# A change to a kernel

A Trainium2 kernel in raw Bass. Each change is traced through the code before it is run; then its result is given, and at the end why.

## The inputs

From the reference program:

~~~python
kernel_name = 'mk_hybrid_d1_jaxref_r8_1a0f43'
~~~

The reference program's inputs, by name, type and shape:

~~~text
L0_attn_a_x: float32 [2, 1024, 256]
L0_attn_a_Wq: float32 [256, 256]
L0_attn_a_Wk: float32 [256, 256]
L0_attn_a_Wv: float32 [256, 256]
L0_attn_a_Wo: float32 [256, 256]
L0_attn_b_attn_norm_w: float32 [256]
L0_attn_b_Wq: float32 [256, 256]
L0_attn_b_Wk: float32 [256, 256]
L0_attn_b_Wv: float32 [256, 256]
L0_attn_b_conv_q: float32 [256, 4]
L0_attn_b_conv_k: float32 [256, 4]
L0_attn_b_conv_v: float32 [256, 4]
L0_attn_b_Wbeta: float32 [32, 256]
L0_attn_b_out_norm_w: float32 [256]
L0_attn_b_Wout: float32 [256, 256]
L0_attn_b_mlp_norm_w: float32 [256]
L0_attn_b_Wgate: float32 [704, 256]
L0_attn_b_Wup: float32 [704, 256]
L0_attn_b_Wdown: float32 [256, 704]
L0_ffn_w_up_q: int32 [1024, 256]
L0_ffn_w_up_scale: float32 [1024, 4]
L0_ffn_b_up: float32 [1024]
L0_ffn_w_up_lora_a: float32 [256, 16]
L0_ffn_w_up_lora_b: float32 [16, 1024]
L0_ffn_w_down_q: int32 [256, 1024]
L0_ffn_w_down_scale: float32 [256, 16]
L0_ffn_b_down: float32 [256]
L0_ffn_w_down_lora_a: float32 [1024, 16]
L0_ffn_w_down_lora_b: float32 [16, 256]
~~~

## The kernel

This version passes the check below. Parts that the changes do not touch are left out, as marked.

~~~python
import concourse.bass as bass
from concourse import mybir
from contextlib import ExitStack
F32 = mybir.dt.float32
BF16 = mybir.dt.bfloat16
I32 = mybir.dt.int32
ACT = mybir.ActivationFunctionType
ALU = mybir.AluOpType
AX = mybir.AxisListType
B, T, D = 2, 1024, 256
H, DK = 32, 8
W = 128
NB = T // W
BT = B * W
KT = D // 128
HH = D // 128
HPH = H // HH
# ... lines 18 to 24 left out
C = 4
NC_ = W // C
VH = 2
VR = DK // VH
PAIRS_K = [(i, j) for j in range(C - 1) for i in range(j + 1, C)]
KV = DK + VR
PAIRS_Q = [(i, j) for i in range(C) for j in range(i + 1)]
NPK, NPQ = len(PAIRS_K), len(PAIRS_Q)
# ... lines 33 to 42 left out
VE = DK + 1
# ... lines 44 to 54 stand in the diff
    with ExitStack() as ctx:
        def sb(name, shape, dt=F32):
            return ctx.enter_context(nc.sbuf_tensor(name, shape, dt))
        def sem(name):
            return ctx.enter_context(nc.semaphore(name))
# ... lines 60 to 65 left out
        ident = sb("ident", [128, 128])
        ones = sb("ones", [128, 128])
# ... lines 68 to 73 stand in the diff
        eps = sb("eps", [128, 6])
        wqkv_a = sb("wqkv_a", [128, KT, 3 * D])
        wo_a = sb("wo_a", [128, KT, D])
# ... lines 77 to 88 left out
        tok = sb("tok", [128, B, D])
        feat = sb("feat", [128, KT, B, W])
        tok_c = sb("tok_c", [128, B, D])
# ... lines 92 to 95 left out
        rstd = sb("rstd", [128, B])
# ... lines 97 to 101 left out
        rstd_c = sb("rstd_c", [128, B])
# ... lines 103 to 107 left out
        z_c = sb("z_c", [128, B, D])
        hid = sb("hid", [128, FT, BT])
        hid_c = sb("hid_c", [128, HALF, BT])
# ... lines 111 to 124 stand in the diff
        tri_mask_f = probs[:, 0, 0:2 * W]
# ... lines 126 to 140 left out
        first = lane_buf[:].rearrange("p (c v i k) -> p c v i k", v=VR, i=C, k=DK + 1)
# ... lines 142 to 149 left out
        bank = [ctx.enter_context(nc.psum_tensor(f"bank{i}", [128, 512], F32)) for i in range(8)]
# ... lines 151 to 166 left out
        vstep = sem("vstep")
# ... lines 168 to 177 left out
        tok_ready = sem("tok_ready")
        turned = sem("turned")
        feat_ready = sem("feat_ready")
# ... lines 181 to 186 stand in the diff
        pieces_out = sem("pieces_out")
        stacks_in = [sem(f"stacks_in{r}") for r in range(RING)]
        pad_in = sem("pad_in")
        stack_init = sem("stack_init")
        sq_rstd = sem("sq_rstd")
        scores1 = sem("scores1")
        max_done = sem("max_done")
        mpieces_ready = sem("mpieces_ready")
        m_turned = sem("m_turned")
        m_copied = sem("m_copied")
        m_in = [sem(f"m_in{r}") for r in range(RING)]
# ... lines 198 to 239 left out
        y_ready = sem("y_ready")
        xy_ready = sem("xy_ready")
        var_c_ready = sem("var_c_ready")
        rstd_c_ready = sem("rstd_c_ready")
        tok_c_ready = sem("tok_c_ready")
# ... lines 245 to 259 left out
        N_UNITS = B * H // 2
# ... lines 261 to 289 left out
        def terms_of(engine, cs, steps=range(C)):
            qc = q_l[:].rearrange("p k (c i) -> p i c k", i=C)
            n_c = cs.stop - cs.start
            for i in steps:
                for v in range(VR):
                    engine.tensor_tensor(out_terms[:, v, :, i, 0:DK], state[:, cs, v, :, C], qc[:, i, cs, :], ALU.mult)
                last = engine.tensor_tensor(
                    out_terms[:, :, :, i, DK:DK + C],
                    mm_[:, i, :, cs].rearrange("p j (o c) -> p o c j", o=1).broadcast_to([128, VR, n_c, C]),
                    u_l[:, cs].rearrange("p c v j -> p v c j"), ALU.mult)
            return last
        def slot(n, g):
            return (n * NG + g) % RING
        def turns(n, g):
            return (n * NG + g) // RING + 1
        @block.sync
        def _(sp):
# ... lines 307 to 322 left out
                        "(h d) t -> d h t", d=DK)).then_inc(stacks_in[r], 16)
            def load_pad(n, r):
                sp.dma_start(k_stack[PADROW:PADROW + 1, r],
                             a["pad_row"][:, n * W:(n + 2) * W].rearrange("a (o t) -> a o t", o=1)
                             .broadcast_to([1, HPH, 2 * W])).then_inc(pad_in, 16)
            def next_stacks(n, g):
                sp.wait_ge(scores2, (n * NG + g - RING + 1) * UPG)
                load_stacks(n, g)
                if n == 1 and g < RING:
                    load_pad(1, slot(n, g))
            def pieces_to_dram(n):
                sp.wait_ge(piece3, n * 2 + 2)
# ... lines 335 to 342 left out
            def load_max(n, g):
                sp.wait_ge(m_copied, n * NG + g + 1)
                for j in range(3):
                    sp.dma_start(q_stack[MROW + j:MROW + j + 1, slot(n, g)], m_rows[j * HPH:(j + 1) * HPH, g % 2, :]
                                 ).then_inc(m_in[slot(n, g)], 16)
# ... lines 348 to 355 left out
            def to_lanes_dma(n, after_c):
# ... lines 357 to 366 left out
                for src, dst in ((lane_q, q_l), (lane_k, k_l)):
                    sp.dma_start(dst[:].rearrange("p k t -> p (k t)"),
                                 src.rearrange("b hh (h o d) t -> (b hh h) o (d t)", o=1, d=DK)
                                 .broadcast_to([B * H, VH, DK * W])).then_inc(lanes_in, 16)
                sp.dma_start(v_l[:].rearrange("p k t -> p (k t)"),
                             lane_v.rearrange("b hh (h v) t -> (b hh h) (v t)", v=VR)).then_inc(lanes_in, 16)
            def body(t, scan=True, following=True, front=True):
# ... lines 374 to 380 stand in the diff
                    next_stacks(t + 2, 0)
                if following:
# ... lines 383 to 395 stand in the diff
                if t + 3 < NB:
                    load_x(t + 3)
                if scan:
# ... lines 399 to 420 left out
            for g in range(RING):
                load_stacks(0, g)
# ... lines 423 to 430 stand in the diff
            body(NB - 2, front=False)
            body(NB - 1, following=False, front=False)
            sp.wait_ge(out_stored, 16 * NB + 16)
        @block.gpsimd
        def _(pool):
# ... lines 436 to 442 left out
            pool.memset(state[:, NC_], 0.0).then_inc(zeroed, 1)
            pool.sem_clear(gstep)
            steps = 0
            def done(ins):
                nonlocal steps
                steps += 1
                ins.then_inc(gstep, 1)
                pool.wait_ge(gstep, steps)
# ... lines 451 to 498 left out
        def _(act):
# ... lines 500 to 515 left out
            def done(ins):
                nonlocal steps
                steps += 1
                ins.then_inc(astep, 1)
                act.wait_ge(astep, steps)
# ... lines 521 to 529 left out
            def norm_a(n, k):
                act.wait_ge(vars_ready, n * 2 + k)
                rsqrt(rstd[:], mv[:, :, 1], lnv[:], 0, 1.0).then_inc(rstd_ready, 1)
            def turn_a(n, k):
                act.wait_ge(turned, n * 3 + k)
                act.copy(feat[:].rearrange("p k b t -> p (k b t)"), bank[0][:]).then_inc(feat_ready, 1)
            def turn_c(n, k):
                act.wait_ge(turned_c, n * 2 + k)
                act.copy(feat_c[:].rearrange("p k b t -> p (k b t)"), bank[7][:]).then_inc(feat_c_ready, 1)
            def hold(n):
# ... lines 540 to 542 left out
                act.copy(x2_c[:], x2[:]).then_inc(held, 1)
            def piece_first(n, s, after_p):
                act.wait_ge(qkv_done, n * 3 + s + 1)
                if after_p and s == 0:
# ... lines 547 to 556 stand in the diff
                    last = act.copy(v_ext[:, b, 1, :, 0:DK],
                                    bank[6][:, b * D:(b + 1) * D].rearrange("p (h d) -> p h d", d=DK))
# ... lines 559 to 564 stand in the diff
                act.activation(probs[:, u % 2], score_bank[u % 2][:], ACT.Exp,
                               scale=float(DK) ** -0.5).then_inc(exp_done, 1)
            def out_rows(n, g):
                act.wait_ge(pv_done, n * NG + g + 1)
                if g:
                    act.wait_ge(o_turned, n * NG + g)
                act.copy(o_rows, bank[5][:]).then_inc(o_copied, 1)
            def attention(n, after_c, front):
                for u in range(N_UNITS):
# ... lines 574 to 576 left out
                    if front:
                        if u == NEXT_AT["rstd"]:
                            norm_next(n + 1)
                        if u == NEXT_AT["turn"]:
                            turn_next(n + 1)
                        if u == NEXT_AT["queries"]:
# ... lines 583 to 601 stand in the diff
                norm_a(n, 1)
                turn_a(n, 2)
# ... lines 604 to 608 left out
            def norms_z(n):
                norm_a(n, 2)
                act.wait_ge(z_ready, n + 1)
# ... lines 612 to 617 stand in the diff
            def raw_of(n, s):
                act.wait_ge(projb_done, n * 4 + s + 2)
                for hh in range(HH):
                    last = act.copy(raw[:, s, hh, :, TAPS - 1:],
                                    bank[1 + s][:, hh * BT:(hh + 1) * BT].rearrange("p (b t) -> p b t", b=B))
                last.then_inc(raw_ready, 1)
            def silu_twice(n, s):
# ... lines 625 to 627 left out
                if s < 2:
                    act.wait_ge(silu_ready, n * 3 + s + 1)
                    act.activation(sqk[:, s], conv[:, s], ACT.Square).then_inc(sq_ready, 1)
            def l2_norms(n):
                for s in range(2):
# ... lines 633 to 635 left out
                    act.activation(sqk[:, s], sqk[:, s], ACT.Exp, scale=-0.5).then_inc(rn_ready, 1)
            def pairs_out(n):
                act.wait_ge(pairs_done, n + 1)
                act.copy(pair_l.rearrange("p a c -> p (a c)"), bank[3][:]).then_inc(pairs_copied, 1)
# ... lines 640 to 645 left out
            def y_norm(n):
                act.wait_ge(y_ready, n + 1)
# ... lines 648 to 653 stand in the diff
                if i >= 2:
                    act.wait_ge(act_ready, n * IT + i - 1)
                act.activation(gate[0:m, i % 2], bank[6 + i % 2][0:m, 0:BT], ACT.Silu).then_inc(gate_ready, 1)
            def norm_c(n):
                act.wait_ge(var_c_ready, n + 1)
                rsqrt(rstd_c[:], mv_c[:, :, 1], lnv_c[:], 0, 1.0).then_inc(rstd_c_ready, 1)
# ... lines 660 to 666 left out
            def body(t, scan=True, following=True, front=True):
# ... lines 668 to 670 left out
                if scan and not following:
                    hold(t)
                if following:
# ... lines 674 to 691 stand in the diff
                    silu_twice(n, 0)
                if scan:
# ... lines 694 to 713 left out
                act.sem_clear(astep)
# ... lines 715 to 740 stand in the diff
            steps = 0
            def mark(ins):
                nonlocal steps
                steps += 1
                ins.then_inc(vstep, 1)
                return steps
            def done(ins):
                dve.wait_ge(vstep, mark(ins))
# ... lines 749 to 766 left out
            def norm_next_vars(n):
                dve.wait_ge(x_loaded, n * 16 + 16)
# ... lines 769 to 781 stand in the diff
                dve.tensor_reduce(mx[:, g, 2 * v:2 * v + 2],
# ... lines 783 to 789 stand in the diff
                dve.wait_ge(vstep, before)
                if step == 1:
                    return mark(dve.scalar_tensor_tensor(out=nm, in0=mx[:, g], scalar=-1.0, in1=mpieces[:, g, 0],
# ... lines 793 to 795 left out
                dve.tensor_tensor(mpieces[:, g, 2], nm, mpieces[:, g, 1], ALU.subtract).then_inc(mpieces_ready, 1)
                return None
            def max_pieces(n, g):
                before = None
                for step in range(4):
                    before = max_piece(n, g, step, before)
# ... lines 802 to 816 left out
            def first_apply(n):
                subtract_scale(x1, tok, mv, rstd, rstd_ready, n * 2 + 1).then_inc(tok_ready, 1)
            def second_residual(n, after_c):
                dve.wait_ge(ffn_done, n + 1)
                dve.wait_ge(x1b_ready, n + 1)
                if after_c:
                    dve.wait_ge(held, n)
                done(dve.tensor_tensor(flat(x2), bank[3][:], flat(x1), ALU.add))
                dve.nop().then_inc(x_used, 1)
# ... lines 826 to 836 stand in the diff
# ... lines 837 to 861 left out
            def products(n, hh):
# ... lines 863 to 866 left out
                at = 0
# ... lines 868 to 898 left out
            def til_column(n, j):
                m = C - 1 - j
                at = PAIRS_K.index((j + 1, j))
# ... lines 902 to 910 left out
            def between(n, at, before, front):
                if at in PIECES_AT:
                    dn, g, step = PIECES_AT[at]
                    if front or not dn:
                        before = max_piece(n + dn, g, step, before)
                if at in MAX_AT:
                    dn, u = MAX_AT[at]
                    if front or not dn:
                        max_unit(n + dn, u)
                if at in OUT_AT:
                    out_scale(n, OUT_AT[at])
                what = FRONT_AT.get(at) if front else None
                if what == "vars":
# ... lines 924 to 935 stand in the diff
# ... lines 936 to 939 left out
                for c in range(lo, hi):
                    at = mark(dve.tensor_tensor(
# ... lines 942 to 946 left out
                    dve.wait_ge(vstep, at)
                    at = mark(dve.tensor_reduce(u_l[:, c], first[:, c], AX.X, ALU.add))
# ... lines 949 to 951 left out
                    at = mark(dve.tensor_tensor(
# ... lines 953 to 957 left out
                    dve.wait_ge(vstep, at)
                    at = mark(dve.tensor_reduce(state[:, c + 1, :, :, C], state[:, c], AX.X, ALU.add))
                    if following:
                        other = between(n + 1, 4 * c + 3, other, front)
                    dve.wait_ge(vstep, at)
# ... lines 963 to 965 left out
# ... lines 966 to 976 stand in the diff
                dve.wait_ge(oss_done, n + 1)
                for hh in range(HH):
                    last = dve.scalar_tensor_tensor(out=o_n[:, hh].rearrange("p b t -> p (b t)"),
                                                    in0=o_t[:, hh].rearrange("p b t -> p (b t)"), scalar=-1.0,
                                                    in1=rs_o[:], op0=ALU.mult, op1=ALU.mult)
                last.then_inc(on_ready, 1)
            def y_of(n):
# ... lines 984 to 995 stand in the diff
                if i == HALF:
                    dve.wait_ge(mlp_half, n + 1)
                dve.tensor_tensor(hid_c[0:m, i % HALF], bank[6 + i % 2][0:m, BT:2 * BT], gate[0:m, i % 2],
                                  ALU.mult).then_inc(act_ready, 1)
# ... lines 1000 to 1006 left out
            def third_apply(n):
                subtract_scale(z_c, tok_c, mv_c, rstd_c, rstd_c_ready, n * 2 + 2).then_inc(tok_c_ready, 1)
# ... lines 1009 to 1014 left out
            def body(t, has_scan=True, following=True, front=True):
# ... lines 1016 to 1020 left out
                else:
                    other = None
# ... lines 1023 to 1035 stand in the diff
                if following:
                    first_residual(n)
                if has_scan:
                    scan(t, CUTS[1], CUTS[2], False, False)
                if following:
# ... lines 1041 to 1070 stand in the diff
                    act_of(t, 3)
                if has_scan:
# ... lines 1073 to 1092 left out
                dve.sem_clear(vstep)
            dve.nop().then_inc(x_used, 1)
# ... lines 1095 to 1104 stand in the diff
            dve.tensor_scalar(q_stack[:], q_stack[:], stack_cols[:, 0:1], None, ALU.add).then_inc(stack_init, 1)
            done(dve.memset(k_stack[:], 0.0))
# ... lines 1107 to 1114 left out
            dve.scalar_tensor_tensor(out=w_dn[:].rearrange("p k n -> p (k n)"), in0=q_dn, scalar=-7.5,
                                     in1=s_dn, op0=ALU.add, op1=ALU.mult).then_inc(dequantised, 1)
# ... lines 1117 to 1126 left out
            for k in range(KT):
# ... lines 1128 to 1137 stand in the diff
                body(t)
            body(NB - 2, front=False)
            body(NB - 1, following=False, front=False)
        @block.tensor
        def _(pe):
            f = feat[:].rearrange("p k b t -> p k (b t)")
            fc = feat_c[:].rearrange("p k b t -> p k (b t)")
            def turn(src, dst_bank):
                for k in range(KT):
                    for b in range(B):
                        at = (k * B + b) * W
                        last = pe.transpose(dst_bank[:, at:at + W], src[:, b, k * 128:(k + 1) * 128], ident[:])
                return last
            def turn_a(n, k):
                pe.wait_ge(tok_ready, n * 3 + k)
                turn(tok, bank[0]).then_inc(turned, 1)
                pe.wait_ge(feat_ready, n * 3 + k)
# ... lines 1155 to 1166 left out
            def to_tokens_c(w, tiles, final):
                for b in range(B):
                    for k, m in tiles:
                        last = pe.matmul(bank[5][:, b * D:(b + 1) * D], hid_c[0:m, k % HALF, b * W:(b + 1) * W],
                                         w[0:m, k, :], start=(b == 0 and k == 0), stop=(k == final),
                                         skip_group_check=True)
                return last
            def queries_keys(n, s):
                if s == 0:
                    pe.wait_ge(feat_next, n + 1)
                for hh in range(HH):
                    for k in range(KT):
                        last = pe.matmul(bank[6 + s][:, hh * BT:(hh + 1) * BT],
# ... lines 1180 to 1185 stand in the diff
                                     wqkv_a[:, k, 2 * D:3 * D], start=(k == 0), stop=(k == KT - 1))
                if b == B - 1:
                    last.then_inc(qkv_done, 1)
            def scores_max(n, u):
                g, v = divmod(u, UPG)
                r = slot(n, g)
                if v == 0:
                    pe.wait_ge(stacks_in[r], turns(n, g) * 16 * STACK_DMAS)
                    if n == 0:
# ... lines 1195 to 1201 stand in the diff
                pb = bank[1 + u % 2][:, 0:2 * SPAN]
                edges = pb.rearrange("p (h k) -> p h k", h=2)
                for e in range(2):
                    pe.matmul(edges[:, :, e * W:e * W + SUB], identb[:],
                              edge_mask[:, e * SUB:(e + 1) * SUB].rearrange("p (o s) -> p o s", o=1)
                              .broadcast_to([128, 2, SUB]), start=(e == 0), stop=False, skip_group_check=True)
                for hp in range(2):
                    for s in range(W // SUB):
                        last = pe.matmul(pb[s * SUB:(s + 1) * SUB, hp * SPAN:(hp + 1) * SPAN],
                                         q_stack[:, r, 2 * v + hp, s * SUB:(s + 1) * SUB],
                                         k_stack[:, r, 2 * v + hp, s * SUB:s * SUB + SPAN],
                                         start=False, stop=True, skip_group_check=True)
                last.then_inc(scores1, 1)
            def turn_max(n, g):
# ... lines 1216 to 1223 stand in the diff
                g, v = divmod(u, UPG)
                r = slot(n, g)
                if u == 0 and n:
                    pe.wait_ge(pairs_copied, n)
                if v == 0:
                    pe.wait_ge(m_in[r], turns(n, g) * 48)
                if u >= 2 or n:
                    pe.wait_ge(exp_done, n * N_UNITS + u - 1)
# ... lines 1232 to 1234 left out
                for hp in range(2):
                    for kb in range(2):
                        at = (hp * 2 + kb) * W
                        last = pe.matmul(pb[:, at:at + W], k_stack[:, r, 2 * v + hp, kb * W:(kb + 1) * W],
                                         q_stack[:, r, 2 * v + hp, :], start=False, stop=True,
                                         skip_group_check=True)
# ... lines 1241 to 1255 left out
            def turn_out(n, g):
                pe.wait_ge(o_copied, n * NG + g + 1)
                if g:
                    pe.wait_ge(o_scaled, n * NG + g)
                for j in range(4):
# ... lines 1261 to 1267 stand in the diff
                    if dn == 0 or dn == 1 and front:
                        scores_max(n + dn, v)
                    if u < N_UNITS:
                        scores(n, u)
                    if front:
                        if u == NEXT_AT["turn"]:
                            turn_next(n + 1)
                        if u == NEXT_AT["queries"]:
# ... lines 1276 to 1288 stand in the diff
                        values(n, u - 1)
# ... lines 1290 to 1301 stand in the diff
                    pe.wait_ge(max_done, (n + 1) * N_UNITS + 2 * UPG)
                to_tokens(bank[1], f, wo_a, [(k, 128) for k in range(KT)]).then_inc(wo_done, 1)
# ... lines 1304 to 1306 left out
            def ffn_up(n, lo, hi, front):
# ... lines 1308 to 1310 left out
                for i in range(lo, hi):
                    if i >= 2:
                        pe.wait_ge(hid_ready, n * FT + i - 1)
                    for k in range(KT):
                        last = pe.matmul(bank[1 + i % 2][:, 0:BT], w_up[:, k, i * 128:(i + 1) * 128],
                                         f[:, k], start=(k == 0), stop=(k == KT - 1))
                    last.then_inc(hid_done, 1)
# ... lines 1318 to 1331 stand in the diff
                                             wqkv_b[:, k, s * D + hh * 128:s * D + (hh + 1) * 128],
                                             f[:, k], start=(k == 0), stop=(k == KT - 1))
                    last.then_inc(projb_done, 1)
            def square_sums(n):
                for s in range(2):
                    pe.wait_ge(raw_ready, n * 3 + s + 1)
                    pe.wait_ge(sq_ready, n * 2 + s + 1)
                    pe.matmul(bank[1 + s][:], head_sum[:], sqk[:, s], start=True, stop=True).then_inc(ss_done, 1)
# ... lines 1340 to 1348 left out
            def output_sums(n, front):
# ... lines 1350 to 1356 stand in the diff
                last.then_inc(oss_done, 1)
            def output_product(n):
                pe.wait_ge(on_ready, n + 1)
                pe.wait_ge(ors_ready, n + 1)
                to_tokens(bank[6], o_n.rearrange("p k b t -> p k (b t)"), wout_b,
                          [(k, 128) for k in range(KT)]).then_inc(wout_done, 1)
            def gate_up(n, i):
                m = inner[i][1]
                if i == 0:
                    pe.wait_ge(feat_c_ready, n * 2 + 1)
                    pe.wait_ge(y_ready, n + 1)
# ... lines 1368 to 1398 left out
            def body(t, scan=True, following=True, front=True):
                n = t + 1
                if following:
                    attention(n, scan, front)
# ... lines 1403 to 1415 stand in the diff
                        gate_up(t, i)
# ... lines 1417 to 1429 left out
            pe.wait_ge(early_in, 16 * (len(early) + 1))
# ... lines 1431 to 1437 stand in the diff
            pe.wait_ge(lora_in, 64)
            for k in range(KT):
# ... lines 1440 to 1446 left out
            pe.wait_ge(lora_added, FT // 2)
# ... lines 1448 to 1457 stand in the diff
            body(NB - 2, front=False)
            body(NB - 1, following=False, front=False)
# ... lines 1460 to 1519 left out
~~~

## The check

Each version is built for the chip and then run in the instruction-level simulator with its race detector on. The run must end, and the outputs must be finite and agree with the reference within bounds. A version can fail by a data race, a semaphore race, a deadlock, NaN or inf, wrong values, a read of memory that it has not written, or a refusal by the build. The simulator fills memory that was never written with NaN and refuses most reads of bytes that still belong to an earlier tile.

## Change 1, to the kernel above

~~~diff
--- before.py
+++ after.py
@@ -44,11 +44,11 @@
 RING = 3
 STEP = 3
 AHEAD = 3
-PASS1 = [(0, s) for s in range(8)] + [(0, s) for s in range(12, 20)] + [(1, s) for s in range(20, 32)]
-LEFT = 4
+PASS1 = [(0, s) for s in range(13, 21)] + [(1, s) for s in range(24, 32)]
+DONE_EARLY = 3
 HOLD_AT = 10
-NEXT_AT = {"rstd": 3, "turn": 6, "queries": 8, "keys": 9, "second": 12}
-MAX_TURN_AT = {2: 11, 3: 21}
+NEXT_AT = {"rstd": 3, "turn": 6, "queries": 8, "keys": 9, "second": 11, "third": 13}
+TURN_AT = 22
 UPG = HPH // 2
 NG = B * HH
 def layer_program(nc, a):
@@ -68,6 +68,7 @@
         head_sum = sb("head_sum", [128, 128])
         to_lanes = sb("to_lanes", [128, B * HH, 128])
         identb = sb("identb", [128, 128], BF16)
+        nidentb = sb("nidentb", [128, 128], BF16)
         edge_mask = sb("edge_mask", [128, 2 * SUB], BF16)
         tri_mask = sb("tri_mask", [128, 2 * W], BF16)
         stack_cols = sb("stack_cols", [128, 2])
@@ -111,14 +112,13 @@
         sqk = sb("sqk", [128, 2, HH * BT])
         conv = sb("conv", [128, 3, HH * BT])
         pieces = conv[:].bitcast(BF16).rearrange("p s (a t) -> p (s a) t", a=2).rearrange("p (s j) t -> p s j t", s=2)
-        rest = sqk
         x_next = hid[:, 0:B, :]
         tok_next = sqk[:, 0].rearrange("p (b d) -> p b d", b=B)
         q_stack = sb("q_stack", [128, RING, HPH, W], BF16)
         k_stack = sb("k_stack", [128, RING, HPH, 2 * W], BF16)
         v_ext = sb("v_ext", [128, B, 2, H, VE])
         mx = sb("mx", [128, NG, HPH])
-        nmx = sb("nmx", [128, NG, HPH])
+        nmx = sb("nmx", [128, HPH])
         mpieces = sb("mpieces", [128, NG, 3, HPH], BF16)
         m_rows = sb("m_rows", [3 * HPH, 2, W], BF16)
         probs = sb("probs", [128, 2, 2 * 2 * W])
@@ -181,6 +181,8 @@
         qkv_done = sem("qkv_done")
         piece1 = sem("piece1")
         rest1 = sem("rest1")
+        rest2 = sem("rest2")
+        nident_ready = sem("nident_ready")
         piece2 = sem("piece2")
         piece3 = sem("piece3")
         v_done = sem("v_done")
@@ -374,7 +376,6 @@
                 n = t + 1
                 if following:
                     next_stacks(n, 3)
-                    load_max(n, 2)
                 if front:
                     pieces_to_dram(t + 2)
                     sp.wait_ge(pieces_out, (t + 2) * 144 + 144)
@@ -383,13 +384,14 @@
                     load_max(n, 3)
                 if front:
                     next_stacks(t + 2, 1)
+                    next_stacks(t + 2, 2)
                     load_max(t + 2, 0)
-                    next_stacks(t + 2, 2)
                     load_max(t + 2, 1)
                 if scan:
                     outputs_out(t)
                     outputs_in(t)
                 if front:
+                    load_max(t + 2, 2)
                     load_residual(t + 2)
                 if following:
                     to_lanes_dma(n, scan)
@@ -423,8 +425,8 @@
                 load_pad(0, g)
             sp.wait_ge(tok_next_ready, 1)
             load_x(1)
-            load_max(0, 0)
-            load_max(0, 1)
+            for g in range(DONE_EARLY):
+                load_max(0, g)
             body(-1, scan=False)
             for t in range(NB - 2):
                 body(t)
@@ -547,10 +549,12 @@
                     act.wait_ge(lanes_out, (n - 1) * 96)
                     act.wait_ge(prod_ready, (n - 1) * HH)
                 act.copy(pieces[:, s, 0], bank[6 + s][:]).then_inc(piece1, 1)
-            def piece_second(n):
-                for s in range(2):
-                    act.wait_ge(rest1, n * 2 + s + 1)
-                    act.copy(pieces[:, s, 1], rest[:, s]).then_inc(piece2, 1)
+            def piece_second(n, s):
+                act.wait_ge(rest1, n * 2 + s + 1)
+                act.copy(pieces[:, s, 1], bank[6 + s][:]).then_inc(piece2, 1)
+            def piece_third(n, s):
+                act.wait_ge(rest2, n * 2 + s + 1)
+                act.copy(pieces[:, s, 2], bank[6 + s][:]).then_inc(piece3, 1)
             def values_out(n):
                 act.wait_ge(qkv_done, n * 3 + 3)
                 for b in range(B):
@@ -559,6 +563,8 @@
                 last.then_inc(v_done, 1)
             def max_rows(n, g):
                 act.wait_ge(m_turned, n * NG + g + 1)
+                if n * NG + g >= 2:
+                    act.wait_ge(m_in[slot(n, g - 2)], turns(n, g - 2) * 48)
                 act.copy(m_rows[:, g % 2], max_bank[0:3 * HPH, 0:W]).then_inc(m_copied, 1)
             def exp_of(n, u):
                 act.wait_ge(scores2, n * N_UNITS + u + 1)
@@ -583,19 +589,20 @@
                             piece_first(n + 1, 0, after_c)
                         if u == NEXT_AT["keys"]:
                             piece_first(n + 1, 1, after_c)
-                        if u == NEXT_AT["second"]:
-                            piece_second(n + 1)
-                    for g in (2, 3):
-                        if u == MAX_TURN_AT[g] + 1:
-                            max_rows(n, g)
+                        for s in range(2):
+                            if u == NEXT_AT["second"] + s:
+                                piece_second(n + 1, s)
+                            if u == NEXT_AT["third"] + s:
+                                piece_third(n + 1, s)
+                    if u == TURN_AT:
+                        max_rows(n, 3)
                     if u and u % UPG == 0:
                         out_rows(n, u // UPG - 1)
-                if front:
-                    max_rows(n + 1, 0)
                 out_rows(n, NG - 1)
                 done(act.copy(v_ext[:, :, 0, :, 0:DK], v_ext[:, :, 1, :, 0:DK]))
                 turn_a(n, 1)
                 if front:
+                    max_rows(n + 1, 0)
                     values_out(n + 1)
                     max_rows(n + 1, 1)
             def ffn_start(n):
@@ -612,6 +619,10 @@
                 for b in range(B):
                     done(act.activation(sq[:], z[:, b], ACT.Square, accum_out=lnv[:, b:b + 1]))
                 rsqrt(rstd[:], lnv[:], lnt[:], 1, 1.0 / D).then_inc(sq_rstd, 1)
+                act.wait_ge(sq_rstd, n + 1)
+                for b in range(B):
+                    last = act.activation(tok[:, b], z[:, b], ACT.Copy, scale=rstd[:, b:b + 1])
+                last.then_inc(tok_ready, 1)
             def beta_exp_of(n):
                 act.wait_ge(projb_done, n * 4 + 1)
                 act.activation(beta_l[:], bank[4][:, 0:W], ACT.Exp, scale=-1.0).then_inc(beta_exp, 1)
@@ -648,6 +659,10 @@
                 for b in range(B):
                     done(act.activation(sq[:], z_c[:, b], ACT.Square, accum_out=lnv_c[:, b:b + 1]))
                 rsqrt(rstd_c[:], lnv_c[:], lnt_c[:], 1, 1.0 / D).then_inc(rstd_c_ready, 1)
+                act.wait_ge(rstd_c_ready, n * 2 + 1)
+                for b in range(B):
+                    last = act.activation(tok_c[:, b], z_c[:, b], ACT.Copy, scale=rstd_c[:, b:b + 1])
+                last.then_inc(tok_c_ready, 1)
             def gate_of(n, i):
                 m = inner[i][1]
                 act.wait_ge(gu_done, n * IT + i + 1)
@@ -674,18 +689,20 @@
                     attention(n, scan, front)
                     ffn_start(n)
                     ffn(n, 0, FT)
+                if following:
+                    norms_z(n)
+                    turn_a(n, 3)
+                    beta_exp_of(n)
+                    raw_of(n, 0)
+                    raw_of(n, 1)
+                if front:
+                    max_rows(t + 2, 2)
+                if following:
+                    raw_of(n, 2)
                 if scan:
                     output_squares(t)
                     output_rstd(t)
-                if following:
-                    norms_z(n)
-                    turn_a(n, 3)
-                    beta_exp_of(n)
-                if scan:
                     y_norm(t)
-                if following:
-                    for s in range(3):
-                        raw_of(n, s)
                 if scan:
                     turn_c(t, 1)
                 if following:
@@ -715,26 +732,27 @@
             act.wait_ge(early_in, 16 * (len(early) + 1))
             norm_next(0)
             turn_next(0)
-            piece_first(0, 0, False)
-            piece_first(0, 1, False)
+            for s in range(2):
+                piece_first(0, s, False)
+            for s in range(2):
+                piece_second(0, s)
+            for s in range(2):
+                piece_third(0, s)
             act.wait_ge(zeroed, 6)
             values_out(0)
-            piece_second(0)
             act.wait_ge(weights_in, 16 * (len(plain) + IT))
-            max_rows(0, 0)
-            max_rows(0, 1)
+            for g in range(DONE_EARLY):
+                max_rows(0, g)
             act.sem_clear(astep)
             body(-1, scan=False)
             for t in range(NB - 2):
                 body(t)
             body(NB - 2, front=False)
             body(NB - 1, following=False, front=False)
-        MAX_AT = {4 * AHEAD + STEP * s + STEP - 1: (dn, (2 * UPG + at) % N_UNITS) for at, (dn, s) in enumerate(PASS1)}
-        PIECES_AT = {4 * AHEAD + STEP * s + k: (dn, g, k) for dn, g, s in ((0, 2, 8), (0, 3, 20), (1, 0, 28))
-                     for k in range(4)}
+        MAX_AT = {4 * AHEAD + STEP * s + STEP - 1: (dn, (DONE_EARLY * UPG + at) % N_UNITS) for at, (dn, s) in enumerate(PASS1)}
+        PIECES_AT = {4 * AHEAD + STEP * 21 + k: (0, 3, k) for k in range(4)}
         OUT_AT = {4 * AHEAD + STEP * s + 1: g for g, s in enumerate((11, 19, 27))}
-        FRONT_AT = {4 * AHEAD + STEP * s: what for s, what in ((1, "vars"), (3, "apply"), (9, "queries"), (10, "keys"),
-                                                               (13, "second"))}
+        FRONT_AT = {4 * AHEAD + STEP * s: what for s, what in ((1, "vars"), (3, "apply"))}
         CUTS = (4 * AHEAD + STEP * N_UNITS) // 4, 28, 29, NC_
         @block.vector
         def _(dve):
@@ -769,13 +787,6 @@
                 variance(x_next, stats, mv, vars_next)
             def norm_next_apply(n):
                 subtract_scale(x_next, tok_next, mv, rstd, rstd_next, n + 1).then_inc(tok_next_ready, 1)
-            def rest_first(n, s):
-                dve.wait_ge(piece1, n * 2 + s + 1)
-                dve.tensor_tensor(rest[:, s], bank[6 + s][:], pieces[:, s, 0], ALU.subtract).then_inc(rest1, 1)
-            def rests_second(n):
-                for s in range(2):
-                    dve.wait_ge(piece2, n * 2 + s + 1)
-                    dve.tensor_tensor(pieces[:, s, 2], rest[:, s], pieces[:, s, 1], ALU.subtract).then_inc(piece3, 1)
             def max_unit(n, u):
                 g, v = divmod(u, UPG)
                 dve.wait_ge(scores1, n * N_UNITS + u + 1)
@@ -783,7 +794,7 @@
                                   bank[1 + u % 2][:, 0:2 * SPAN].rearrange("p (h k) -> p h k", h=2),
                                   AX.X, ALU.max).then_inc(max_done, 1)
             def max_piece(n, g, step, before):
-                nm = nmx[:, g]
+                nm = nmx[:]
                 if step == 0:
                     dve.wait_ge(max_done, n * N_UNITS + (g + 1) * UPG)
                     return mark(dve.tensor_scalar(mpieces[:, g, 0], mx[:, g], -1.0, None, ALU.mult))
@@ -826,11 +837,6 @@
                 variance(x2, stats, mv, vars_ready)
             def z_of(n):
                 subtract_scale(x2, z, mv, rstd, rstd_ready, n * 2 + 2).then_inc(z_ready, 1)
-            def z_tok(n):
-                dve.wait_ge(sq_rstd, n + 1)
-                for b in range(B):
-                    last = dve.tensor_scalar(tok[:, b], z[:, b], rstd[:, b:b + 1], None, ALU.mult)
-                last.then_inc(tok_ready, 1)
             def convolve(n, s, front):
                 dve.wait_ge(raw_ready, n * 3 + s + 1)
                 if front and s == 0:
@@ -924,12 +930,6 @@
                     norm_next_vars(n + 1)
                 if what == "apply":
                     norm_next_apply(n + 1)
-                if what == "queries":
-                    rest_first(n + 1, 0)
-                if what == "keys":
-                    rest_first(n + 1, 1)
-                if what == "second":
-                    rests_second(n + 1)
                 return before
             def scan(n, lo, hi, following, front):
                 kc = k_l[:].rearrange("p k (c i) -> p c k i", i=C)
@@ -966,11 +966,13 @@
             def reduce_terms(half):
                 cs = slice(half * NC_ // 2, (half + 1) * NC_ // 2)
                 return dve.tensor_reduce(o_l[:, :, cs], out_terms, AX.X, ALU.add)
-            def half_outputs(n):
+            def first_outputs(n):
                 dve.wait_ge(terms_ready, n + 1)
                 dve.wait_ge(pairs_kept, n + 1)
                 done(reduce_terms(0))
-                done(terms_of(dve, slice(NC_ // 2, NC_)))
+                return mark(terms_of(dve, slice(NC_ // 2, NC_)))
+            def second_outputs(terms):
+                dve.wait_ge(vstep, terms)
                 reduce_terms(1).then_inc(o_ready, 1)
             def output_norm(n):
                 dve.wait_ge(ors_ready, n + 1)
@@ -984,12 +986,6 @@
                 dve.wait_ge(wout_done, n + 1)
                 dve.wait_ge(held, n + 1)
                 dve.tensor_tensor(flat(z_c), bank[6][:], flat(z_c), ALU.add).then_inc(y_ready, 1)
-            def y_tok(n):
-                dve.wait_ge(rstd_c_ready, n * 2 + 1)
-                dve.wait_ge(y_ready, n + 1)
-                for b in range(B):
-                    last = dve.tensor_scalar(tok_c[:, b], z_c[:, b], rstd_c[:, b:b + 1], None, ALU.mult)
-                last.then_inc(tok_c_ready, 1)
             def act_of(n, i):
                 m = inner[i][1]
                 dve.wait_ge(gate_ready, n * IT + i + 1)
@@ -1023,13 +1019,16 @@
                     for at in range(4 * AHEAD, 4 * CUTS[0]):
                         other = between(n, at, other, front)
                 if front:
-                    for u in range(2 * UPG - LEFT, 2 * UPG):
+                    max_pieces(t + 2, 0)
+                    for u in range(UPG, UPG + 4):
                         max_unit(t + 2, u)
                 if following:
                     out_scale(n, 3)
                     dve.wait_ge(o_scaled, n * 4 + 4)
                     dve.nop().then_inc(tok_ready, 1)
                 if front:
+                    for u in range(UPG + 4, 2 * UPG):
+                        max_unit(t + 2, u)
                     max_pieces(t + 2, 1)
                 if has_scan:
                     scan(t, CUTS[0], CUTS[1], False, False)
@@ -1041,30 +1040,34 @@
                     first_apply(n)
                 if has_scan:
                     scan(t, CUTS[2], CUTS[3], False, False)
+                    terms = first_outputs(t)
+                if following:
+                    second_residual(n, has_scan)
+                if front:
+                    max_unit(t + 2, 2 * UPG)
+                    max_unit(t + 2, 2 * UPG + 1)
+                if following:
+                    z_of(n)
+                if front:
+                    for u in range(2 * UPG + 2, 3 * UPG):
+                        max_unit(t + 2, u)
                 if has_scan:
-                    half_outputs(t)
-                if following:
-                    second_residual(n, has_scan)
-                if has_scan:
-                    output_norm(t)
-                if following:
-                    z_of(n)
-                if has_scan:
-                    y_of(t)
-                if following:
-                    z_tok(n)
+                    second_outputs(terms)
+                if front:
+                    max_pieces(t + 2, 2)
+                if following:
                     beta_of(n)
-                if has_scan:
-                    y_tok(t)
                 if following:
                     convolve(n, 0, front)
                     convolve(n, 1, front)
                 if has_scan:
-                    act_of(t, 0)
+                    output_norm(t)
                 if following:
                     convolve(n, 2, front)
                     keep_taps()
                 if has_scan:
+                    y_of(t)
+                    act_of(t, 0)
                     act_of(t, 1)
                     act_of(t, 2)
                 if has_scan:
@@ -1095,10 +1098,8 @@
             dve.nop().then_inc(out_stored, 16)
             dve.wait_ge(early_in, 16 * (len(early) + 1))
             norm_next_vars(0)
+            dve.tensor_scalar(nidentb[:], ident[:], -1.0, None, ALU.mult).then_inc(nident_ready, 1)
             norm_next_apply(0)
-            rest_first(0, 0)
-            rest_first(0, 1)
-            rests_second(0)
             dve.wait_ge(zeroed, 6)
             dve.wait_ge(consts_in, 16 * len(consts))
             dve.wait_ge(pad_out, 16 * 3 * HH)
@@ -1128,10 +1129,10 @@
                 for w, i in ((wqkv_b[:, k], 0), (wbeta[:, k], 0), (wout_b[:, k], 1), (wgu[:, k], 2)):
                     last = dve.tensor_scalar(w, w, norm_w[:, i, k:k + 1], None, ALU.mult)
             last.then_inc(weights_scaled, 1)
-            for u in range(2 * UPG):
-                max_unit(0, u)
-            max_pieces(0, 0)
-            max_pieces(0, 1)
+            for g in range(DONE_EARLY):
+                for u in range(g * UPG, (g + 1) * UPG):
+                    max_unit(0, u)
+                max_pieces(0, g)
             dve.sem_clear(vstep)
             body(-1, has_scan=False)
             for t in range(NB - 2):
@@ -1180,6 +1181,10 @@
                                          wqkv_a[:, k, s * D + hh * 128:s * D + (hh + 1) * 128],
                                          fc[:, k], start=(k == 0), stop=(k == KT - 1))
                 last.then_inc(qkv_done, 1)
+            def leave_out(n, s, j, piece, rest):
+                pe.wait_ge(piece, n * 2 + s + 1)
+                pe.matmul(bank[6 + s][:], nidentb[:], pieces[:, s, j], start=False, stop=True,
+                          skip_group_check=True).then_inc(rest, 1)
             def values_in(n, b):
                 for k in range(KT):
                     last = pe.matmul(bank[6][:, b * D:(b + 1) * D], feat_c[:, k, b, :],
@@ -1195,7 +1200,7 @@
                         pe.wait_ge(pad_in, 16 * RING)
                     elif n == 1 and g < RING:
                         pe.wait_ge(pad_in, 16 * (RING + g + 1))
-                    if g == 2 and n:
+                    if g == DONE_EARLY and n:
                         pe.wait_ge(rn_ready, n * 2)
                 if n or u >= 2:
                     pe.wait_ge(max_done, n * N_UNITS + u - 1)
@@ -1216,8 +1221,8 @@
                 pe.wait_ge(mpieces_ready, n * NG + g + 1)
                 if n or g:
                     pe.wait_ge(m_copied, n * NG + g)
-                if g == 2 and n + 1 < NB:
-                    pe.wait_ge(rest1, n * 2 + 4)
+                if g == DONE_EARLY and n + 1 < NB:
+                    pe.wait_ge(piece3, n * 2 + 4)
                 pe.transpose(max_bank[0:3 * HPH, 0:W], mpieces[:, g].rearrange("p j h -> p (j h)"),
                              identb[:]).then_inc(m_turned, 1)
             def scores(n, u):
@@ -1261,7 +1266,7 @@
                     last = pe.transpose(bank[0][:, j * W:(j + 1) * W], o_rows[:, j * W:(j + 1) * W], ident[:])
                 last.then_inc(o_turned, 1)
             def attention(n, after_c, front):
-                first = {s: (dn, (2 * UPG + at) % N_UNITS) for at, (dn, s) in enumerate(PASS1)}
+                first = {s: (dn, (DONE_EARLY * UPG + at) % N_UNITS) for at, (dn, s) in enumerate(PASS1)}
                 pe.wait_ge(v_done, n + 1)
                 for u in range(N_UNITS + 1):
                     dn, v = first.get(u, (2, 0))
@@ -1276,13 +1281,13 @@
                             queries_keys(n + 1, 0)
                         if u == NEXT_AT["keys"]:
                             queries_keys(n + 1, 1)
-                    for g in (2, 3):
-                        if u == MAX_TURN_AT[g]:
-                            turn_max(n, g)
-                    if u == N_UNITS and front:
-                        turn_max(n + 1, 0)
-                        scores_max(n + 1, 2 * UPG - LEFT)
-                        scores_max(n + 1, 2 * UPG - LEFT + 1)
+                        for s in range(2):
+                            if u == NEXT_AT["second"] - 1 + s:
+                                leave_out(n + 1, s, 0, piece1, rest1)
+                            if u == NEXT_AT["third"] - 1 + s:
+                                leave_out(n + 1, s, 1, piece2, rest2)
+                    if u == TURN_AT:
+                        turn_max(n, 3)
                     if u == 1 and n > 1:
                         pe.wait_ge(out_ready, n - 1)
                     if u:
@@ -1290,12 +1295,18 @@
                     if u > UPG and u % UPG == 2:
                         turn_out(n, u // UPG - 1)
                 if front:
-                    for v in range(2 * UPG - LEFT + 2, 2 * UPG):
+                    for v in range(UPG, UPG + 4):
                         scores_max(n + 1, v)
                 turn_out(n, NG - 1)
+                if front:
+                    for v in range(UPG + 4, UPG + 6):
+                        scores_max(n + 1, v)
                 pe.wait_ge(tok_ready, n * 3 + 1)
                 turn(tok, bank[0]).then_inc(turned, 1)
                 if front:
+                    for v in range(UPG + 6, 2 * UPG):
+                        scores_max(n + 1, v)
+                    turn_max(n + 1, 0)
                     values_in(n + 1, 0)
                 pe.wait_ge(feat_ready, n * 3 + 1)
                 if front:
@@ -1318,14 +1329,18 @@
             def ffn_down(n):
                 pe.wait_ge(hid_ready, n * FT + FT)
                 to_tokens(bank[3], hid, w_dn, [(k, 128) for k in range(FT)]).then_inc(ffn_done, 1)
-            def beta_in(n):
+            def beta_in(n, front):
+                if front:
+                    pe.wait_ge(max_done, (n + 1) * N_UNITS + DONE_EARLY * UPG)
                 for b in range(B):
                     for k in range(KT):
                         last = pe.matmul(bank[4][b * H * VH:(b + 1) * H * VH, 0:W], wbeta[:, k, :], feat[:, k, b, :],
                                          start=(k == 0), stop=(k == KT - 1))
                 last.then_inc(projb_done, 1)
-            def delta_in(n):
+            def delta_in(n, front):
                 for s in range(3):
+                    if s == 2 and front:
+                        turn_max(n + 1, 2)
                     for hh in range(HH):
                         for k in range(KT):
                             last = pe.matmul(bank[1 + s][:, hh * BT:(hh + 1) * BT],
@@ -1350,7 +1365,7 @@
                 pe.wait_ge(osq_ready, n + 1)
                 if front:
                     pe.wait_ge(v_done, n + 3)
-                    pe.wait_ge(m_copied, (n + 2) * NG + 2)
+                    pe.wait_ge(m_copied, (n + 2) * NG + DONE_EARLY)
                 for hh in range(HH):
                     last = pe.matmul(bank[6][:, 0:BT], ones[:], o_n[:, hh].rearrange("p b t -> p (b t)"),
                                      start=(hh == 0), stop=(hh == HH - 1))
@@ -1403,13 +1418,16 @@
                     ffn_up(n, 0, HALF, front)
                     ffn_up(n, HALF, FT, front)
                     ffn_down(n)
+                if front:
+                    for v in range(2 * UPG, DONE_EARLY * UPG):
+                        scores_max(t + 2, v)
+                if following:
+                    turn_a(n, 3)
+                    beta_in(n, front)
+                    delta_in(n, front)
                 if scan:
                     output_sums(t, front)
                     output_product(t)
-                if following:
-                    turn_a(n, 3)
-                    beta_in(n)
-                    delta_in(n)
                 if scan:
                     turn_c(t, 1)
                     for i in range(IT):
@@ -1431,7 +1449,12 @@
             turn_next(0)
             queries_keys(0, 0)
             queries_keys(0, 1)
-            pe.wait_ge(rest1, 2)
+            pe.wait_ge(nident_ready, 1)
+            for s in range(2):
+                leave_out(0, s, 0, piece1, rest1)
+            for s in range(2):
+                leave_out(0, s, 1, piece2, rest2)
+            pe.wait_ge(piece3, 2)
             values_in(0, 0)
             values_in(0, 1)
             pe.wait_ge(v_done, 1)
@@ -1448,10 +1471,10 @@
             pe.wait_ge(weights_scaled, 1)
             pe.wait_ge(consts_cast, 1)
             pe.wait_ge(stack_init, 2)
-            for u in range(2 * UPG):
+            for u in range(DONE_EARLY * UPG):
                 scores_max(0, u)
-            turn_max(0, 0)
-            turn_max(0, 1)
+            for g in range(DONE_EARLY):
+                turn_max(0, g)
             body(-1, scan=False)
             for t in range(NB - 2):
                 body(t)
~~~

### Trace

1. Hunks in the diff's order.
- Constants: `PASS1` shrinks to 16 entries, `DONE_EARLY = 3`, new `NEXT_AT` entries, `TURN_AT = 22`.
- SBUF: `nidentb` (256 bytes a partition) is added, `nmx` loses its group dimension, and the alias `rest = sqk` goes.
- Semaphores: `rest2` and `nident_ready` are added.
- Sync: `next_stacks` and `load_max` are reordered, and three groups are loaded at the start.
- ACT: `piece_second` and `piece_third` copy `bank[6 + s]` to `pieces`. `max_rows` gains a wait on `m_in`. `tok` and `tok_c` are scaled on ACT. The body is reordered.
- Schedule tables: `MAX_AT`, `PIECES_AT` and `FRONT_AT` are rebuilt.
- DVE: the rests, `z_tok` and `y_tok` go. `half_outputs` is split, the body is reordered and `nidentb` is made.
- PE: `leave_out` is added on banks 6 and 7. `turn_max` and `scores_max` move, `beta_in` waits on `max_done`, and `delta_in` takes `turn_max(n + 1, 2)`. The prologue changes.

2. Schedule tables. `DONE_EARLY * UPG` = 24, since `UPG` = 8. Entries 0..7 of `PASS1` give units 24..31 of layer block n at s = 13..20. Entries 8..15 give units 0..7 of n + 1 at s = 24..31. The last `MAX_AT` key is 12 + 93 + 2 = 107, below 4 * `CUTS[0]` = 108. The keys 75..78 of `PIECES_AT` follow unit 31 at 12 + 60 + 2 = 74. PE turns group 3 at u = 22 and `scores` first needs it at u = 24. The counts agree. Units 8..15 follow the attention loop in both engines' code (8..11, then 12..15), and 16..23 follow `second_residual` on DVE and `ffn_down` on PE, so the order of `scores1` and `max_done` matches.

3. `nmx` with one group. Can two groups interleave in it? `max_piece` for group 3 runs at keys 75..78. Groups 0, 1 and 2 run later as whole `max_pieces` calls on the same DVE queue. Each step waits for the one before through `dve.wait_ge(vstep, before)`. The last reader signals only `mpieces_ready`, with no DVE wait printed, but the next group's `nmx` write comes only after further work and a marked wait on its own step 0. The write of step 1 goes behind that wait, so no overlap is likely.

4. Sync and ACT loops. `max_rows(n, g)` waits for `m_in` of group number n*NG + g - 2, which is the load of the same `m_rows` half. For group (n + 1, 2) it waits on (n + 1, 0), loaded by `load_max(t + 2, 0)` before `outputs_out(t)`. For (n, 3) it waits on (n, 1), loaded in the previous body. For (n + 1, 0) it is (n, 2), also loaded earlier. No cycle shows. The place of `turn_max(n + 1, 1)` stands in left-out lines.

5. Handshake of `leave_out` in attention. At u = 8 and 9 PE runs `queries_keys`. ACT copies the first pieces in its units 8 and 9. PE waits for `piece1` at u = 10 and 11. ACT copies the second pieces at 11 and 12, PE subtracts again at 12 and 13, and ACT copies the third at 13 and 14. At each PE wait the needed ACT unit lies below u, and its scores have been issued, so this does not lock. Counts: `piece1` >= n*2 + s + 1 matches one increment per s, and likewise for `rest1`, `piece2` and `rest2`. PE and ACT are never on one of these banks together.

6. Operands of `leave_out`. `nidentb` is BF16 [128, 128], written by DVE as -1 times `ident` and ordered by `nident_ready` before the first use. `pieces[:, s, j]` is BF16 with 512 columns. The output is a whole 2 KiB bank, within the limit of one matmul. The types and size are legal.

7. Does the subtraction accumulate? The line is `pe.matmul(bank[6 + s][:], nidentb[:], pieces[:, s, j], start=False, stop=True,`. What the bank's written-bits are at that moment is decided by `queries_keys`: for each hh, two matmuls on `bank[6 + s][:, hh * BT:(hh + 1) * BT]` with `start=(k == 0), stop=(k == KT - 1)`. `BT` = 256 and `KT` = 2. The trip hh = 0, k = 0 clears the bank and sets columns 0..255, and k = 1 adds. The trip hh = 1, k = 0 is again a start. The Trainium skill's PSUM page states that a starting matmul clears the bits, not the data, of the whole 2 KiB bank on the quadrants it writes, whichever columns it names. So columns 0..255 keep their values but lose their bits. Columns 256..511 are set, and k = 1 adds there.

8. Is the bank-wide clear what the passing kernel itself depends on? `scores_max` starts only at e = 0 on the edge columns, then issues the products with `start=False` over the whole `SPAN`, including columns that no edge matmul may cover. `to_tokens_c` starts only at `b == 0 and k == 0`, and b = 1 writes other columns of bank 5 without a start. Both would add onto old sums if a start cleared only its own columns. So the code agrees with the page.

9. Numbers through the failure, block 0, s = 0. The prologue runs `queries_keys(0, 0)`, then `leave_out(0, 0, 0, piece1, rest1)`, with no matmul on bank 6 in between. Let x be the projection and p0 = bf16(x). In columns 256..511 the bank becomes x - p0, as meant. In columns 0..255 the bit is clear, so the matmul overwrites: the bank becomes -p0 and the bits are set. ACT copies piece 1 = -p0. The second `leave_out` now accumulates: -p0 - (-p0) = 0, and piece 2 = 0. The three pieces sum to zero for hh = 0.

10. Consequence. The same holds for s = 1 and for each later block, so queries and keys of the first 16 heads have pieces summing to zero. Those heads' scores come out as zero or badly wrong, the softmax over them loses its data, and the values are averaged with the mask alone. Everything stays finite, since maximum and exponent are formed from the same wrong scores. `skip_group_check=True` turns off a check that might have objected.

11. Remaining places. `tok` on ACT: `act.wait_ge(sq_rstd, n + 1)` orders the scale operand `rstd` after its write, and `z` was waited for by `z_ready`. `tok_c` has `act.wait_ge(rstd_c_ready, n * 2 + 1)`, and `y_ready` comes first. `second_outputs` waits for `vstep` at `terms`, which orders its input. `beta_in` waits for 24 maxima before reusing banks; `turn_max(n + 1, 2)` before s = 2 needs `mpieces` from DVE, which DVE issues before any `convolve`. No cycle was found there.

12. Weighing. No race or hang shows in the printed lines. The overwrite of columns 0..255 is certain on every schedule, needs no timing, and gives finite but wrong attention in half of the heads. The forecast is wrong values.

Verdict before the run: it gives wrong values (chance of passing: 6 in 100).

### Result

The version failed with a semaphore race.

~~~text
SemaphoreRace: SP (I-212) increments semaphore 140:pad_in from 64 to 80 and is not ordered after PE (I-8548)'s wait for it >= 64, which can be met by SP (I-193) (incremented it to 64) and also by this update: on hardware the wait may pass after either.
~~~

## Trying a fix

I-193 is SP's `load_pad` for block 1, group 0 (48 to 64), and I-212 is group 1's (64 to 80). I-8548 is PE's wait `16 * (RING + g + 1)` = 64. SP loads group 1 once `scores2` reaches 24, after `scores(0, 23)`. The old `PASS1` met unit 0 of block 1 at s = 20; the new one meets it at s = 24, so nothing orders that increment after the wait. Group 2 repeats this: `scores2` at 32 against the wait for 80, now after the loop. Each pad load must follow the landing of the earlier ones; an SP wait on `pad_in` covers both and leaves the schedule alone. Separately, step 7's overwrite still waits behind this message: `queries_keys` must start once per bank, so that `leave_out` accumulates.

~~~diff
--- before.py
+++ after.py
@@ -332,4 +332,5 @@
                 load_stacks(n, g)
                 if n == 1 and g < RING:
+                    sp.wait_ge(pad_in, 16 * (RING + g))
                     load_pad(1, slot(n, g))
             def pieces_to_dram(n):
@@ -1180,5 +1181,6 @@
                         last = pe.matmul(bank[6 + s][:, hh * BT:(hh + 1) * BT],
                                          wqkv_a[:, k, s * D + hh * 128:s * D + (hh + 1) * 128],
-                                         fc[:, k], start=(k == 0), stop=(k == KT - 1))
+                                         fc[:, k], start=(hh == 0 and k == 0), stop=(k == KT - 1),
+                                         skip_group_check=True)
                 last.then_inc(qkv_done, 1)
             def leave_out(n, s, j, piece, rest):
~~~

SP waits for 48, 64 and 80 before the three block 1 pad loads, so each increment follows every increment that an earlier PE wait counted. Those loads are already issued, so the new waits add no cycle. The single start leaves both halves' written-bits set, and the half hh = 1 still overwrites at k = 0, its bits being clear. The remaining risk is another race or bank conflict from the reordered bodies, whose left-out lines cannot be checked. Chance of passing: 70 in 100.

The patched version passed the check.

The run confirms that the race is gone and the values agree; the patched version was not run on a chip. The patch cures the fault and gives up only some overlap of pad loads. For g = 0 the new wait is not needed. "Each pad load must follow the landing of the earlier ones" is too strong: following PE's wait would also do. No run tested the `start=(hh == 0 and k == 0)` hunk alone.

## Why change 1 failed

An increment that a wait did not count is safe when it is ordered after the wait or after the increments that the wait counted. Before the change the first held, because PE met each pad wait before the scores that let SP go on. `load_max(n, 3)` follows the turn at u = 22, too early to replace that. The Trainium skill's DMA page says that with two DMAs in flight on one semaphore a wait may pass before the first has landed, so a chip could read a stale pad row (not run).

The trace in hindsight. Step 12's "No race or hang shows in the printed lines" was false. Step 4 followed `m_in` only, and no step visited `pad_in`, though step 1 listed the reordered `next_stacks`. Step 2 had "Entries 8..15 give units 0..7 of n + 1 at s = 24..31" and checked the counts, the table keys and the order of `scores1` and `max_done`, but not the `pad_in` waits inside `scores_max`. `pe.wait_ge(pad_in, 16 * (RING + g + 1))` stood in the diff's context, and `sp.wait_ge(scores2, (n * NG + g - RING + 1) * UPG)` in the kernel; 24 scores against u = 24 shows the loss.

Steps 7 to 10 name a second fault that the PSUM page supports: the start at hh = 1 clears the bits of columns 0..255. The patched version does not have it, since it has `start=(hh == 0 and k == 0)`. No run shows its effect, because the race was reported instead.

To carry over. When a schedule table moves a wait later on its queue, recompute for each semaphore the wait reads which instruction holds back the next increment. A counter shared by several DMA slots may have been safe only through the old position.
